# A change to a kernel

A Trainium2 kernel in raw Bass. Each change is traced through the code before it is run; then its result is given, and at the end why.

## The inputs

From the reference program:

~~~python
kernel_name = 'mk_early_fusion_d1_tok_img768_r4_8b5317'
~~~

The reference program's inputs, by name, type and shape:

~~~text
x: float32 [32, 3, 224, 224]
txt: float32 [32, 128, 192]
L0_tok_pl_w: float32 [192, 3, 16, 16]
L0_tok_pl_b: float32 [192]
L0_tok_pl_dw: float32 [192, 1, 3, 3]
L0_tok_pl_pw: float32 [192, 192, 1, 1]
L0_tok_pl_pwb: float32 [192]
L0_tok_pg_w1: float32 [192, 768, 1, 1]
L0_tok_pg_b1: float32 [192]
L0_tok_pg_dw: float32 [192, 1, 3, 3]
L0_tok_pg_pw: float32 [192, 192, 1, 1]
L0_tok_pg_pwb: float32 [192]
L0_tok_pg_w2: float32 [192, 192, 1, 1]
L0_tok_pg_b2: float32 [192]
L0_tok_alpha: float32 [1, 192, 1, 1]
L0_tok_f1_dw: float32 [192, 1, 3, 3]
L0_tok_f1_pw: float32 [192, 192, 1, 1]
L0_tok_f1_pwb: float32 [192]
L0_tok_f2_dw: float32 [192, 1, 3, 3]
L0_tok_f2_pw: float32 [192, 192, 1, 1]
L0_tok_f2_pwb: float32 [192]
L0_tok_f3_dw: float32 [192, 1, 3, 3]
L0_tok_f3_pw: float32 [192, 192, 1, 1]
L0_tok_f3_pwb: float32 [192]
L0_tok_ln_g: float32 [192]
L0_tok_ln_b: float32 [192]
L0_tok_cls: float32 [1, 1, 192]
L0_attn_qw1: float32 [192, 192]
L0_attn_qb1: float32 [192]
L0_attn_qw2: float32 [192, 192]
L0_attn_qb2: float32 [192]
L0_attn_kw1: float32 [192, 192]
L0_attn_kb1: float32 [192]
L0_attn_kw2: float32 [192, 192]
L0_attn_kb2: float32 [192]
L0_attn_vw1: float32 [192, 192]
L0_attn_vb1: float32 [192]
L0_attn_vw2: float32 [192, 192]
L0_attn_vb2: float32 [192]
L0_attn_ln_w: float32 [192]
L0_attn_ln_b: float32 [192]
L0_ffn_w_in: float32 [1024, 192]
L0_ffn_g_in: float32 [192]
L0_ffn_w_out: float32 [192, 512]
L0_ffn_g_out: float32 [512]
~~~

## The kernel

This version passes the check below. Parts that the changes do not touch are left out, as marked.

~~~python
import concourse.bass as bass
from concourse import mybir
from contextlib import ExitStack
F32 = mybir.dt.float32
BF16 = mybir.dt.bfloat16
F16 = mybir.dt.float16
ALU = mybir.AluOpType
ACT = mybir.ActivationFunctionType
AXX = mybir.AxisListType.X
P = 128
D = 192
DB = D - P
IMAGES, SIDE, PATCH, CHANNELS = 32, 14, 16, 3
PAIRS = IMAGES // 2
N_PATCH = SIDE * SIDE
N_TXT = 128
T = 1 + N_PATCH + N_TXT
TILES = 3
ROWS = [P, P, T - 2 * P]
# ... lines 20 to 22 left out
SPAN = 64
# ... lines 24 to 30 left out
PW_ = SIDE + 2
PAD_A = (2 * SIDE + 3) * PW_
PAD_B = PW_ * PW_
# ... lines 34 to 51 left out
PW_G, PW_W2, PW_L = range(3)
# ... lines 53 to 64 stand in the diff
    with ctx:
        def sb(name, shape, dt=F32):
            return ctx.enter_context(nc.sbuf_tensor(name, shape, dt))
        def sem(name):
            return ctx.enter_context(nc.semaphore(name))
# ... lines 70 to 89 left out
        c_ws = sb("c_ws", [P, 10])
        x_sb = sb("x_sb", [P, KC, 2 * N_PATCH])
        padA = [sb(f"padA{i}", [P, PAD_A]) for i in range(3)]
        padB = [sb(f"padB{i}", [P, PAD_B]) for i in range(3)]
# ... lines 94 to 101 left out
        mv_tok = sb("mv_tok", [P, 4, 2])
        rs_tok, nm_tok = sb("rs_tok", [P, 4]), sb("nm_tok", [P, 4])
        h_sb = sb("h_sb", [P, NT, D])
# ... lines 105 to 110 left out
        v_sb = sb("v_sb", [P, TILES, 2, D])
        sc0 = sb("sc0", [P, 2, 2 * P])
        sc1 = sb("sc1", [P, 2, P + ROWS[2]])
        sc2 = sb("sc2", [P, 2, ROWS[2]])
        y_sb = sb("y_sb", [P, NT, D])
        st_a = sb("st_a", [P, NT, 6])
        mv_a = sb("mv_a", [P, NT, 2])
        rs_a, nm_a = sb("rs_a", [P, NT]), sb("nm_a", [P, NT])
        st_y = sb("st_y", [P, NT, 6])
        mv_y = sb("mv_y", [P, NT, 2])
        rs_y, nm_y = sb("rs_y", [P, NT]), sb("nm_y", [P, NT])
        h2 = [sb(f"h2_{i}", [P, NT, D]) for i in range(2)]
# ... lines 123 to 128 stand in the diff
        th = sb("th", [P, HID])
# ... lines 130 to 135 left out
        s2 = sb("s2", [P, 8])
        dq2 = [sb(f"dq2_{i}", [P, 1]) for i in range(2)]
        o_sb = [sb(f"o_sb{i}", [P, D]) for i in range(2)]
# ... lines 139 to 143 left out
        pF = pGT[:, 2 * P:2 * P + D]
        s_early = sem("s_early")
        s_cst = sem("s_cst")
        s_zero = sem("s_zero")
        s_gate = sem("s_gate")
        s_abs = sem("s_abs")
        s_abs2 = sem("s_abs2")
        s_wq = sem("s_wq")
        s_fold = sem("s_fold")
        s_foldev = sem("s_foldev")
        x_loaded = sem("x_loaded")
        emb_full, emb_out = sem("emb_full"), sem("emb_out")
        e_tap, h_tap = sem("e_tap"), sem("h_tap")
        e_mul, h_mul = sem("e_mul"), sem("h_mul")
        e_sum, h_sum = sem("e_sum"), sem("h_sum")
        e_pw, h_pw = sem("e_pw"), sem("h_pw")
        g_act, glob_saved, loc_saved, f1_act = sem("g_act"), sem("glob_saved"), sem("loc_saved"), sem("f1_act")
        h_mixed, r_added = sem("h_mixed"), sem("r_added")
        z_step = sem("z_step")
        z_aff = sem("z_aff")
        tok_h, cls_put, txt_loaded = sem("tok_h"), sem("cls_put"), sem("txt_loaded")
        ln1 = sem("ln1")
        hb_done = sem("hb_done")
        stats_seen = sem("stats_seen")
        x_normed, y_normed, z_normed = sem("x_normed"), sem("y_normed"), sem("z_normed")
        at_full = sem("at_full")
        at_act = sem("at_act")
        v_ready, sc_masked = sem("v_ready"), sem("sc_masked")
        a6 = sem("a6")
        y_scaled, h2_ready = sem("y_scaled"), sem("h2_ready")
        f1s = sem("f1s")
        f_tr1, f_xq, f_in, f_th, f_y = sem("f_tr1"), sem("f_xq"), sem("f_in"), sem("f_th"), sem("f_y")
        f_ss, f_yg, f_s2, f_tr2, f_yq = sem("f_ss"), sem("f_yg"), sem("f_s2"), sem("f_tr2"), sem("f_yq")
        f_o, f_out = sem("f_o"), sem("f_out")
        rs_z, rs_1, rs_o, rs_f, rr_f, rr_h = (sem(x) for x in ("rs_z", "rs_1", "rs_o", "rs_f", "rr_f", "rr_h"))
# ... lines 179 to 184 stand in the diff
        def colB(name, lo=0, hi=P):
            i = 2 * VECTORS.index(name) + 1
            return c_col[lo:hi, i:i + 1]
# ... lines 188 to 192 left out
        def inner_A(t, img):
            lo = (1 + img * (SIDE + 1)) * PW_
            return t[:, lo:lo + SIDE * PW_].rearrange("p (r c) -> p r c", c=PW_)[:, :, 1:1 + SIDE]
        def inner_B(t, lo=0, hi=P):
# ... lines 197 to 199 left out
        def tap_view(t, rows, k):
            lo = (k // 3) * PW_
# ... lines 202 to 205 left out
            return ap.unsqueeze(1).to_broadcast([ap.shape[0], n, D])
# ... lines 207 to 212 stand in the diff
            if layer < F1_:
# ... lines 214 to 228 left out
                  (w_f3[:], f3w), (w_v2[:], v2w), (c_gout[:], gout), (c_mask[:], mask), (c_id[:], ident)]
# ... lines 230 to 236 stand in the diff
        N_ZERO = len(FILL)
        def all_turns(turn):
            for it in range(PAIRS + DEPTH - 1):
                turn(it, it % 2, [0 <= it - k < PAIRS for k in range(DEPTH)])
        block = ctx.enter_context(nc.Block())
        @block.sync
        def _(sp):
            def load_x(pair):
                if not first(pair):
# ... lines 246 to 255 stand in the diff
                    sp.wait_ge(hb_done, b)
                for img in range(2):
                    sp.dma_start(h_sb[ROWS[2]:P, img * TILES + 1, :],
                                 txt[b * 2 + img, 0:P - ROWS[2], :]).then_inc(txt_loaded, 16)
                    sp.dma_start(h_sb[0:ROWS[2], img * TILES + 2, :],
                                 txt[b * 2 + img, P - ROWS[2]:N_TXT, :]).then_inc(txt_loaded, 16)
            def load_cls(b):
                sp.wait_ge(tok_h, (b + 1) * 2)
                for img in range(2):
                    sp.dma_start(h_sb[0:1, img * TILES, :], cls).then_inc(cls_put, 16)
            def turn(it, par, on):
                if on[5]:
                    store(it - 5, 0)
                if on[0]:
                    if not first(it):
                        load_x(it)
# ... lines 272 to 280 stand in the diff
            for dst, src in EARLY:
                sp.dma_start(dst, src).then_inc(s_early, 16)
            load_x(0)
            for dst, src in CONSTS:
                sp.dma_start(dst, src).then_inc(s_cst, 16)
# ... lines 286 to 292 stand in the diff
            def square(i, chunks, dstA, dstB, n, after):
# ... lines 294 to 366 left out
            def scores(a, img):
# ... lines 368 to 370 left out
                at = 0
# ... lines 372 to 378 left out
            def mixed_values(a, i):
# ... lines 380 to 385 left out
                for j, (img, t) in enumerate(parts):
# ... lines 387 to 389 left out
                    elif t == 1:
                        mm(dst, sc1[:, img, 0:P], v_sb[:, 1, img, :], start=True, stop=False)
                        done = mm(dst, sc0[:, img, P:2 * P], v_sb[:, 0, img, :], start=False, stop=True)
                    else:
                        mm(dst, sc2[0:n2, img, :], v_sb[0:n2, 2, img, :], start=True, stop=False)
# ... lines 395 to 438 stand in the diff
            def layer_ready(pair, layer):
# ... lines 440 to 469 left out
            def layer_F3(b, img):
# ... lines 471 to 474 left out
                for t, m in ((0, P), (1, ROWS[2])):
                    lo = t * P
# ... lines 477 to 480 left out
            def weight_totals():
                pe.wait_ge(s_zero, N_ZERO)
                pe.wait_ge(s_abs, 3)
# ... lines 484 to 494 stand in the diff
                    rounded_token_transposes(it - 5, 0)
                if on[4]:
                    mlp_half(it - 4, "qw2", U_Q2, hq)
                if on[5]:
                    ffn_in(it - 5, 0)
                if on[4]:
                    mlp_wide(it - 4, "kw2", U_K2, hk)
                if on[3]:
# ... lines 503 to 515 stand in the diff
                    rounded_token_transposes(it - 5, 1)
# ... lines 517 to 591 left out
                if on[5]:
                    ffn_out(it - 5, 3)
# ... lines 594 to 604 stand in the diff
                    layer_L(it - 1)
# ... lines 606 to 620 left out
        def _(act):
# ... lines 622 to 659 left out
            def mixed_values_out(a, i):
# ... lines 661 to 667 left out
                lo, hi = (img * TILES + t for img, t in parts)
# ... lines 669 to 714 left out
            def round_tokens(f, par, n):
# ... lines 716 to 750 stand in the diff
                for n, (scratch, w) in enumerate(((hb_sb, w_in32[:, 0, :]), (w_g, w_in32[:, 1, :]),
                                                  (h2[0], w_out32[:].rearrange("p a b -> p (a b)")))):
                    go(scratch[:].rearrange("p a b -> p (a b)")[:, 0:w.shape[1]], w, ACT.Abs,
                       accum_out=c_ws[:, n:n + 1]).then_inc(s_abs, 1)
            def glob_out(it):
                base = it * 2 * PWS
                act.wait_ge(e_pw, base + 2 * PW_G + 1)
                go(g2A[:, :], pA[:, 0:2 * N_PATCH], ACT.Gelu, bias=colA("pg_pwb"))
                act.wait_ge(e_pw, base + 2 * PW_G + 2)
# ... lines 760 to 775 left out
            def f1_out(it):
                base = it * 2 * PWS
                act.wait_ge(h_pw, base + 2 * PW_F1 + 1)
# ... lines 779 to 782 left out
            def turn(it, par, on):
                odd = 1 - par
# ... lines 785 to 858 left out
                if on[5]:
                    mean_square(it - 5, 4, odd)
                if on[0]:
                    products(it, G_, range(5, 6))
# ... lines 863 to 869 stand in the diff
                    mlp_out(it - 3, U_V1, hv, "vb1", ACT.Gelu, 0)
                if on[2]:
# ... lines 872 to 878 stand in the diff
                if on[3]:
# ... lines 880 to 882 left out
                if on[5]:
                    round_hidden(it - 5, 4)
                if on[3]:
                    mlp_out(it - 3, U_V1, hv, "vb1", ACT.Gelu, 2)
# ... lines 887 to 894 stand in the diff
                    products(it - 2, F3_, range(6, 7))
# ... lines 896 to 908 left out
                if on[4]:
# ... lines 910 to 916 stand in the diff
                    mlp_out(it - 3, U_K2, k2, "kb2", ACT.Identity, 0)
# ... lines 918 to 927 left out
                    mlp_out(it - 3, U_K2, k2, "kb2", ACT.Identity, 1)
# ... lines 929 to 935 stand in the diff
                if on[3]:
                    mlp_out(it - 3, U_K2, k2, "kb2", ACT.Identity, 2)
# ... lines 938 to 944 stand in the diff
                if on[0]:
# ... lines 946 to 1000 left out
# ... lines 1001 to 1016 stand in the diff
                    v.tensor_scalar(mm_, mx, c2, Q_EPS, ALU.mult, ALU.max).then_inc(f_s2, 1)
# ... lines 1018 to 1024 stand in the diff
            def taps(pair, s, *ks):
                tap, base = taps_at(pair, s)
                pad, acc = padA[min(s, 2)], accA[ACC[s]][:, 1:1 + ROWS_A * SIDE]
                run = pAcc[:, 0:ROWS_A * SIDE]
                for k in ks:
                    if k == 0:
# ... lines 1031 to 1049 left out
                        v.tensor_scalar(grid(run), tap_view(pad, ROWS_A, k), tapcol(s, 0, k), None,
                                        ALU.mult).then_inc(tap, 1)
                    else:
                        dve.wait_ge(tap, base + k)
# ... lines 1054 to 1110 left out
            def input_stats(a):
# ... lines 1112 to 1119 left out
                v.tensor_scalar(rs_a[:, :], mv_a[:, :, 1], LN_EPS, None, ALU.add).then_inc(ln1, 1)
# ... lines 1121 to 1128 left out
            def output_stats(a):
# ... lines 1130 to 1136 left out
                v.tensor_scalar(nm_y[:, :], mv_y[:, :, 0], -1.0, None, ALU.mult)
                v.tensor_scalar(rs_y[:, :], mv_y[:, :, 1], LN_EPS, None, ALU.add).then_inc(a6, 1)
            def hidden_bn(f, par, tiles):
# ... lines 1140 to 1156 stand in the diff
                v.tensor_scalar(rs, mv_f[:, :, 1], LN_EPS, None, ALU.add).then_inc(f1s, 1)
            def token_gain(f, par, tiles):
# ... lines 1159 to 1176 stand in the diff
                dve.wait_ge(rs_f, f + 1)
                v.tensor_tensor(t1, mv_f[:, :, 1], rs, ALU.mult).then_inc(f1s, 1)
                dve.wait_ge(f1s, base + 6)
                v.tensor_tensor(ms, t1, rs, ALU.mult).then_inc(f1s, 1)
                dve.wait_ge(f1s, base + 7)
                v.tensor_scalar(rr, ms, RMS_EPS, None, ALU.add).then_inc(f1s, 1)
            def token_scale_3(f, par):
                rs, t1, ms, rr, c1, mx, mm_, inv, qs, hd, kk, ks = (sm[par][:, j, :] for j in range(12))
                count = [f * F1_STEPS + 8]
                def done(ins):
                    count[0] = count[0] + 1
                    ins.then_inc(f1s, 1)
                    dve.wait_ge(f1s, count[0])
# ... lines 1190 to 1192 left out
                done(v.tensor_scalar(mm_, t1, Q_EPS, None, ALU.max))
                done(v.reciprocal(inv, mm_))
                done(v.tensor_scalar(hd, mm_, c_ws[:, 8:9], None, ALU.mult))
                done(v.scalar_tensor_tensor(kk, hd, 2.0, hd, ALU.mult, ALU.mult))
# ... lines 1197 to 1219 stand in the diff
                m = ROWS[t]
                src = pT[(U_V2 + t) % 2][0:m, 0:2 * D].rearrange("p (i d) -> p i d", i=2)
                v.tensor_tensor(v_sb[0:m, t, :, :], src, wide(row("vb2", m), 2), ALU.add).then_inc(v_ready, 1)
            def scores_out(a, img):
# ... lines 1224 to 1228 left out
                v.tensor_tensor(sc2[0:n2, img, :], src[0:n2, SEAM + n1:SEAM + n1 + n2], c_mask[0:n2, 0:n2],
                                ALU.mult).then_inc(sc_masked, 1)
# ... lines 1231 to 1250 left out
            def turn(it, par, on):
                odd = 1 - par
# ... lines 1253 to 1255 left out
                if on[2]:
# ... lines 1257 to 1263 stand in the diff
                    hidden_round(0, it - 5, 2, odd)
                    hidden_round(1, it - 5, 2, odd)
# ... lines 1266 to 1284 left out
                if on[5]:
                    lifted(it - 5, 3)
                if on[1]:
                    taps(it - 1, L_, 0)
                    taps(it - 1, L_, 1)
# ... lines 1290 to 1303 stand in the diff
# ... lines 1304 to 1320 left out
                if on[4]:
                    token_gain(it - 4, par, range(0, 3))
                if on[2]:
# ... lines 1324 to 1332 stand in the diff
                    if first(it - 1):
# ... lines 1334 to 1342 left out
                if on[2]:
# ... lines 1344 to 1355 stand in the diff
                    token_scale_3(it - 4, par)
                if on[2]:
# ... lines 1358 to 1381 stand in the diff
                if on[4]:
                    gated(it - 4, 0)
# ... lines 1384 to 1393 left out
                if on[2]:
# ... lines 1395 to 1401 stand in the diff
                    hidden_round(0, it - 4, 0, par)
# ... lines 1403 to 1429 left out
                if on[0]:
# ... lines 1431 to 1437 stand in the diff
                    input_bn(it - 2, range(0, 3))
                if on[4]:
                    hidden_round(1, it - 4, 1, par)
# ... lines 1441 to 1487 left out
        def _(pool):
            g = nc.gpsimd
            def root(ap):
# ... lines 1491 to 1504 stand in the diff
                pr = prod[ACC[s] ^ 1]
                if j == 0:
                    pool.wait_ge(muls, made + 1)
                    g.tensor_tensor(pr[:, 0:2, :], pr[:, 0:2, :], pr[:, 2:4, :], ALU.add).then_inc(added, 1)
                elif j == 1:
                    pool.wait_ge(muls, made + 2)
                    g.tensor_tensor(pr[:, 4:6, :], pr[:, 4:6, :], pr[:, 6:8, :], ALU.add).then_inc(added, 1)
                elif j == 2:
                    pool.wait_ge(added, base + 2)
                    g.tensor_tensor(pr[:, 0:2, :], pr[:, 0:2, :], pr[:, 4:6, :], ALU.add).then_inc(added, 1)
                elif j == 3:
                    pool.wait_ge(added, base + 3)
                    g.tensor_tensor(pr[:, 0, :], pr[:, 0, :], pr[:, 1, :], ALU.add).then_inc(added, 1)
                else:
# ... lines 1519 to 1524 left out
                    pool.wait_ge(added, base + 4)
                    g.tensor_tensor(accB[ACC[s]][:, 1:1 + N_PATCH], pr[:, 0, :], pr[:, TAPS - 1, :],
                                    ALU.add).then_inc(added, 1)
            def center(rs, nm, at, after):
                root(rs[:, :]).then_inc(after, 1)
                pool.wait_ge(after, at)
                g.tensor_tensor(nm[:, :], nm[:, :], rs[:, :], ALU.mult).then_inc(after, 1)
# ... lines 1532 to 1537 left out
            def output_gain(f):
                pool.wait_ge(y_normed, (f + 1) * 2)
                g.tensor_tensor(y_sb[:, :, :], y_sb[:, :, :], wide(row("attn_ln_w"), NT),
                                ALU.mult).then_inc(y_scaled, 1)
# ... lines 1542 to 1548 stand in the diff
                pool.wait_ge(tok_h, (c + 1) * 2)
                pool.wait_ge(cls_put, (c + 1) * 32)
                pool.wait_ge(txt_loaded, (c + 1) * 64)
                if not first(c):
                    pool.wait_ge(h2_ready, c)
                g.tensor_tensor(hb_sb[:, :, :], h_sb[:, :, :], wide(row("attn_ln_b"), NT),
                                ALU.add).then_inc(hb_done, 1)
# ... lines 1556 to 1558 left out
            def first_root(f, par):
                pool.wait_ge(f1s, f * F1_STEPS + 3)
                root(sm[par][:, 0, :]).then_inc(rs_f, 1)
            def second_root(f, par):
                pool.wait_ge(f1s, f * F1_STEPS + 8)
                root(sm[par][:, 3, :]).then_inc(rr_f, 1)
            def token_gain(b, t):
                if first(b):
                    pool.wait_ge(s_cst, ALL_CONSTS)
                pool.wait_ge(z_normed, b + 1)
                m = (P, ROWS[2])[t]
                g.tensor_tensor(z_tok[0:m, t, :, :], z_tok[0:m, t, :, :], wide(row("ln_g", m), 2),
                                ALU.mult).then_inc(z_aff, 1)
# ... lines 1572 to 1579 left out
            def turn(it, par, on):
# ... lines 1581 to 1616 left out
                if on[5]:
                    hidden_scale(it - 5, 4)
                    hidden_root(it - 5, 4)
                if on[4]:
                    second_root(it - 4, par)
# ... lines 1622 to 1629 stand in the diff
                    sum_products(it - 2, F3_, 3)
# ... lines 1631 to 1739 left out
~~~

## The check

Each version is built for the chip and then run in the instruction-level simulator with its race detector on. The run must end, and the outputs must be finite and agree with the reference within bounds. A version can fail by a data race, a semaphore race, a deadlock, NaN or inf, wrong values, a read of memory that it has not written, or a refusal by the build. The simulator fills memory that was never written with NaN and refuses most reads of bytes that still belong to an earlier tile.

## Change 1, to the kernel above

~~~diff
--- before.py
+++ after.py
@@ -53,12 +53,30 @@
 PW_F1, PW_F2, PW_F3 = range(3)
 PWS = 3
 NT = 2 * TILES
+NF = NT - 1
+SPARE = ROWS[2] - SPAN
+LEFT = (11, PAIRS - 1)
 F1_STEPS, S2_STEPS, WQ_STEPS, GATE_STEPS = 16, 6, 14, 8
 DEPTH = 7
 def first(pair):
     return pair == 0
 def last(pair):
     return pair == PAIRS - 1
+def tiles_of(f):
+    return NF + (f in LEFT)
+def tile_no(f, n):
+    return f * NF + sum(x < f for x in LEFT) + n
+def last_tile(f):
+    return f, tiles_of(f) - 1
+def left_rows(f):
+    return 2 * SPARE * (f - (LEFT[0] if f > LEFT[0] else -1))
+def rows_of(f, n):
+    return P if n < NF else left_rows(f)
+def stores_of(f, n):
+    return 1 if n not in (2, NF) else 2 if n == 2 else left_rows(f) // SPARE
+TILE_LIST = [(f, n) for f in range(PAIRS) for n in range(tiles_of(f))]
+def stores_before(g, parity):
+    return 16 * sum(stores_of(*TILE_LIST[i]) for i in range(parity, g, 2))
 def build(nc, xt, txt, cls, squares, f3w, v2w, plw, w1w, haar, cols, broads, gout, win, wout, mask,
           ident, out):
     ctx = ExitStack()
@@ -123,6 +141,7 @@
         st_f = sb("st_f", [P, NT, 6])
         mv_f = sb("mv_f", [P, NT, 2])
         sm = [sb(f"sm{i}", [P, 12, NT]) for i in range(2)]
+        left = [sb(f"left{i}", [P, D]) for i in range(2)]
         w_g = sb("w_g", [P, NT, D])
         r1 = sb("r1", [P, NT, 2 * P])
         xq = sb("xq", [P, 2, P], BF16)
@@ -179,6 +198,7 @@
         f_e = sem("f_e")
         r1_ready, r2_ready = sem("r1_ready"), sem("r2_ready")
         stored = [sem("stored0"), sem("stored1")]
+        taken, joined = sem("taken"), sem("joined")
         def colA(name):
             i = 2 * VECTORS.index(name)
             return c_col[:, i:i + 1]
@@ -207,6 +227,8 @@
         def low16(ap):
             h = ap.bitcast(F16)
             return h[:, 0:h.shape[1]:2]
+        def joint(f, par, n):
+            return h2[par][:, n, :] if n < NF else left[f > LEFT[0]][0:left_rows(f), :]
         def tok_cols(t):
             return slice(t * P, t * P + ROWS[t])
         def taps_at(pair, layer):
@@ -230,7 +252,7 @@
         ALL_EARLY, ALL_CONSTS = 16 * len(EARLY), 16 * len(CONSTS)
         Y_UNITS = ((U_Y, ((0, 0), (0, 1))), (U_Y + 1, ((0, 2), (1, 2))), (U_Y + 2, ((1, 0), (1, 1))))
         CELLS = [(img, t, (P, ROWS[2])[t]) for img in range(2) for t in range(2)]
-        FILL = [(t[:], 0.0) for t in (*padA, *padB, h_sb, y_sb, v_sb, sc2, mv_tok, mv_a, mv_y, mv_f, w_g)]
+        FILL = [(t[:], 0.0) for t in (*padA, *padB, *sm, h_sb, y_sb, v_sb, sc2, mv_tok, mv_a, mv_y, mv_f, w_g)]
         FILL += [(t[:, 0:1], 0.0) for t in (*accA, *accB)]
         FILL += [(c_mhalf[:], -0.5)]
         FILL += [(q2[:, 2:4, :], 0.0), (sc0[:, :, SEAM:2 * P], 0.0), (r1[:, :, D:2 * P], MAGIC_H), (c_ones[:], 1.0)]
@@ -246,10 +268,28 @@
                     sp.wait_ge(emb_full, pair * EMBS)
                 sp.dma_start(x_sb[:].rearrange("p k n -> p (k n)"), xt[pair]).then_inc(x_loaded, 16)
             def store(f, n):
-                img, t = n // TILES, n % TILES
-                sp.wait_ge(f_out, f * NT + n + 1)
-                sp.dma_start(out[f * 2 + img, tok_cols(t), :],
-                             o_sb[n % 2][0:ROWS[t], :]).then_inc(stored[n % 2], 16)
+                at = tile_no(f, n) % 2
+                sp.wait_ge(f_out, tile_no(f, n) + 1)
+                if n == NF:
+                    for i in range(left_rows(f) // SPARE):
+                        image = 2 * f + 2 - left_rows(f) // SPARE + i
+                        sp.dma_start(out[image, T - SPARE:T, :],
+                                     o_sb[at][i * SPARE:(i + 1) * SPARE, :]).then_inc(stored[at], 16)
+                elif n == 2:
+                    for img in range(2):
+                        sp.dma_start(out[f * 2 + img, 2 * P:T - SPARE, :],
+                                     o_sb[at][img * SPAN:(img + 1) * SPAN, :]).then_inc(stored[at], 16)
+                else:
+                    img, t = n // TILES, n % TILES
+                    sp.dma_start(out[f * 2 + img, tok_cols(t), :], o_sb[at][:, :]).then_inc(stored[at], 16)
+            def join(f, par):
+                sp.wait_ge(h2_ready, f + 1)
+                lo = left_rows(f) - 2 * SPARE
+                for img in range(2):
+                    sp.dma_start(left[f > LEFT[0]][lo + img * SPARE:lo + (img + 1) * SPARE, :],
+                                 h2[par][SPAN:ROWS[2], 2 + img * TILES, :]).then_inc(taken, 16)
+                sp.wait_ge(taken, (f + 1) * 32)
+                sp.dma_start(h2[par][SPAN:P, 2, :], h2[par][0:SPAN, 2 + TILES, :]).then_inc(joined, 16)
             def load_txt(b):
                 if not first(b):
                     sp.wait_ge(x_normed, b * TILES)
@@ -272,9 +312,13 @@
                 if on[5]:
                     store(it - 5, 1)
                     store(it - 5, 2)
+                if on[4]:
+                    join(it - 4, par)
+                if on[5]:
                     store(it - 5, 3)
-                    store(it - 5, 4)
-                    store(it - 5, 5)
+                    if it - 5 in LEFT:
+                        store(it - 5, 4)
+                    store(*last_tile(it - 5))
                 if on[2]:
                     load_txt(it - 2)
                     load_cls(it - 2)
@@ -286,7 +330,7 @@
             sp.wait_ge(s_zero, N_ZERO)
             all_turns(turn)
             for parity in range(2):
-                sp.wait_ge(stored[parity], 16 * PAIRS * TILES)
+                sp.wait_ge(stored[parity], stores_before(len(TILE_LIST), parity))
         @block.tensor
         def _(pe):
             mm = nc.tensor.matmul
@@ -395,44 +439,44 @@
                         done = mm(dst, sc1[:, img, P:P + n2], v_sb[:, 1, img, :], start=False, stop=True)
                 done.then_inc(at_full, 1)
             def rounded_token_transposes(f, n):
-                m = ROWS[n % TILES]
+                m = rows_of(f, n)
                 if n == 0 and first(f):
                     pe.wait_ge(s_wq, WQ_STEPS)
-                pe.wait_ge(r1_ready, f * NT + n + 1)
+                pe.wait_ge(r1_ready, tile_no(f, n) + 1)
                 if not (first(f) and n == 0):
-                    pe.wait_ge(f_y, (f * NT + n) * 2)
+                    pe.wait_ge(f_y, tile_no(f, n) * 2)
                 if not (first(f) and n < 2):
-                    pe.wait_ge(f_out, f * NT + n - 1)
+                    pe.wait_ge(f_out, tile_no(f, n) - 1)
                 for c in range(2):
                     done = nc.tensor.transpose(pGT16[:, c * P:c * P + m], low16(r1[0:m, n, c * P:(c + 1) * P]),
                                                c_id16[0:m, 0:m])
                 done.then_inc(f_tr1, 1)
             def ffn_in(f, n):
-                m = ROWS[n % TILES]
-                pe.wait_ge(f_xq, f * NT + n + 1)
+                m = rows_of(f, n)
+                pe.wait_ge(f_xq, tile_no(f, n) + 1)
                 if not (first(f) and n < 2):
-                    pe.wait_ge(f_yq, f * NT + n - 1)
+                    pe.wait_ge(f_yq, tile_no(f, n) - 1)
                 for half, dst in ((0, pUP), (1, pGT)):
                     for c in range(2):
                         done = mm(dst[0:m, :], xq[:, c, 0:m], w_in[:, c, half * HID:(half + 1) * HID],
                                   start=c == 0, stop=c == 1)
                 done.then_inc(f_in, 1)
             def rounded_hidden_transposes(f, n):
-                m = ROWS[n % TILES]
-                pe.wait_ge(r2_ready, f * NT + n + 1)
-                if last(f) and n == NT - 1:
-                    pe.wait_ge(f_yq, f * NT + n)
+                m = rows_of(f, n)
+                pe.wait_ge(r2_ready, tile_no(f, n) + 1)
+                if last(f) and n == NF:
+                    pe.wait_ge(f_yq, tile_no(f, n))
                 else:
-                    pe.wait_ge(f_y, (f * NT + n + 2) * 2)
+                    pe.wait_ge(f_y, (tile_no(f, n) + 2) * 2)
                 for c in range(4):
                     done = nc.tensor.transpose(pUP16[:, c * P:c * P + m], low16(r2[0:m, c * P:(c + 1) * P]),
                                                c_id16[0:m, 0:m])
                 done.then_inc(f_tr2, 1)
             def ffn_out(f, n):
-                m = ROWS[n % TILES]
-                pe.wait_ge(f_yq, f * NT + n + 1)
+                m = rows_of(f, n)
+                pe.wait_ge(f_yq, tile_no(f, n) + 1)
                 if not (first(f) and n == 0):
-                    pe.wait_ge(f_out, f * NT + n)
+                    pe.wait_ge(f_out, tile_no(f, n))
                 for c in range(4):
                     done = mm(pF[0:m, :], yq[:, c, 0:m], w_out[:, c, :], start=c == 0, stop=c == 3)
                 done.then_inc(f_o, 1)
@@ -484,11 +528,13 @@
                 mm(pGT[:, 0:3], c_ones[:, :], c_ws[:, 0:3], start=True, stop=True).then_inc(s_abs2, 1)
             def turn(it, par, on):
                 if on[6]:
-                    rounded_hidden_transposes(it - 6, 4)
+                    if it - 6 in LEFT:
+                        rounded_hidden_transposes(it - 6, 4)
                 if on[4]:
                     mlp_wide(it - 4, "qw2", U_Q2, hq)
                 if on[6]:
-                    ffn_out(it - 6, 4)
+                    if it - 6 in LEFT:
+                        ffn_out(it - 6, 4)
                 if on[1]:
                     embed_chunk(it - 1, EMB_GA, range(2, 4))
                 if on[5]:
@@ -503,13 +549,13 @@
                     layer_F3(it - 3, 0)
                     layer_F3(it - 3, 1)
                 if on[6]:
-                    rounded_hidden_transposes(it - 6, 5)
+                    rounded_hidden_transposes(*last_tile(it - 6))
                 if on[1]:
                     embed_chunk(it - 1, EMB_GA, range(4, 6))
                 if on[4]:
                     mlp_half(it - 4, "kw2", U_K2, hk)
                 if on[6]:
-                    ffn_out(it - 6, 5)
+                    ffn_out(*last_tile(it - 6))
                 if on[4]:
                     values(it - 4, 0)
                 if on[5]:
@@ -594,11 +640,13 @@
                 if on[3]:
                     mlp_wide(it - 3, "vw1", U_V1, xT)
                 if on[5]:
-                    rounded_token_transposes(it - 5, 5)
+                    if it - 5 in LEFT:
+                        rounded_token_transposes(it - 5, 5)
                 if on[0]:
                     embed_chunk(it, EMB_GA, range(0, 2))
                 if on[5]:
-                    ffn_in(it - 5, 5)
+                    if it - 5 in LEFT:
+                        ffn_in(it - 5, 5)
                 if on[3]:
                     mlp_half(it - 3, "vw1", U_V1, xT)
                 if on[1]:
@@ -716,35 +764,35 @@
                 if n == 0:
                     act.wait_ge(f1s, (f + 1) * F1_STEPS)
                     if not first(f):
-                        act.wait_ge(f_tr1, f * NT)
-                m = ROWS[n % TILES]
+                        act.wait_ge(f_tr1, tile_no(f, 0))
+                m = rows_of(f, n)
                 go(r1[0:m, n, 0:D], w_g[0:m, n, :], ACT.Copy, scale=sm[par][0:m, 8, n:n + 1],
                    bias=MAGIC_H).then_inc(r1_ready, 1)
             def round_hidden(f, n):
-                m = ROWS[n % TILES]
-                act.wait_ge(f_s2, (f * NT + n + 1) * S2_STEPS)
+                m = rows_of(f, n)
+                act.wait_ge(f_s2, (tile_no(f, n) + 1) * S2_STEPS)
                 go(r2[0:m, :], yg[0:m, :], ACT.Copy, scale=s2[0:m, 6:7], bias=MAGIC_H).then_inc(r2_ready, 1)
             def rounded_hidden(f, n):
-                m = ROWS[n % TILES]
-                act.wait_ge(f_tr2, f * NT + n + 1)
+                m = rows_of(f, n)
+                act.wait_ge(f_tr2, tile_no(f, n) + 1)
                 if not (first(f) and n == 0):
-                    act.wait_ge(f_o, f * NT + n)
+                    act.wait_ge(f_o, tile_no(f, n))
                 src = pUP16[:, 0:4 * P].rearrange("p (c n) -> p c n", c=4)
                 go(yq[:, :, 0:m], src[:, :, 0:m], ACT.Copy, bias=-HALF_BIAS).then_inc(f_yq, 1)
             def rounded_tokens(f, n):
-                m = ROWS[n % TILES]
-                act.wait_ge(f_tr1, f * NT + n + 1)
+                m = rows_of(f, n)
+                act.wait_ge(f_tr1, tile_no(f, n) + 1)
                 src = pGT16[:, 0:2 * P].rearrange("p (c n) -> p c n", c=2)
                 go(xq[:, :, 0:m], src[:, :, 0:m], ACT.Copy, bias=-HALF_BIAS).then_inc(f_xq, 1)
             def gate_tanh(f, n, par):
-                m = ROWS[n % TILES]
-                act.wait_ge(f_in, f * NT + n + 1)
+                m = rows_of(f, n)
+                act.wait_ge(f_in, tile_no(f, n) + 1)
                 go(th[0:m, :], pGT[0:m, :], ACT.Tanh, scale=sm[par][0:m, 9, n:n + 1]).then_inc(f_th, 1)
             def mean_square(f, n, par):
-                m = ROWS[n % TILES]
-                act.wait_ge(f_y, (f * NT + n + 1) * 2)
+                m = rows_of(f, n)
+                act.wait_ge(f_y, (tile_no(f, n) + 1) * 2)
                 go(sq_f[0:m, :], y_f[0:m, :], ACT.Square, accum_out=s2[0:m, 0:1]).then_inc(f_ss, 1)
-                act.wait_ge(f_ss, f * NT + n + 1)
+                act.wait_ge(f_ss, tile_no(f, n) + 1)
                 go(s2[0:m, 1:2], s2[0:m, 0:1], ACT.Copy, scale=sm[par][0:m, 11, n:n + 1], bias=RMS_EPS).then_inc(f_e, 1)
             def weight_sums():
                 act.wait_ge(s_cst, ALL_CONSTS)
@@ -863,7 +911,8 @@
                 if on[2]:
                     products(it - 2, F3_, range(0, 1))
                 if on[5]:
-                    rounded_tokens(it - 5, 5)
+                    if it - 5 in LEFT:
+                        rounded_tokens(it - 5, 5)
                 if on[2]:
                     products(it - 2, F3_, range(1, 2))
                 if on[3]:
@@ -872,7 +921,8 @@
                     products(it - 2, F3_, range(2, 3))
                     products(it - 2, F3_, range(3, 4))
                 if on[5]:
-                    gate_tanh(it - 5, 5, odd)
+                    if it - 5 in LEFT:
+                        gate_tanh(it - 5, 5, odd)
                 if on[2]:
                     products(it - 2, F3_, range(4, 5))
                     products(it - 2, F3_, range(5, 6))
@@ -887,8 +937,10 @@
                 if on[0]:
                     products(it, G_, range(7, 8))
                 if on[5]:
-                    mean_square(it - 5, 5, odd)
-                    rounded_hidden(it - 5, 4)
+                    if it - 5 in LEFT:
+                        mean_square(it - 5, 5, odd)
+                    if it - 5 in LEFT:
+                        rounded_hidden(it - 5, 4)
                 if on[4]:
                     round_tokens(it - 4, par, 0)
                 if on[2]:
@@ -910,7 +962,8 @@
                     gate_tanh(it - 4, 0, par)
                     round_tokens(it - 4, par, 1)
                 if on[5]:
-                    round_hidden(it - 5, 5)
+                    if it - 5 in LEFT:
+                        round_hidden(it - 5, 5)
                 if on[0]:
                     products(it, G_, range(8, 9))
                 if on[3]:
@@ -929,7 +982,7 @@
                 if on[1]:
                     products(it - 1, F1_, range(4, 5))
                 if on[5]:
-                    rounded_hidden(it - 5, 5)
+                    rounded_hidden(*last_tile(it - 5))
                 if on[4]:
                     mean_square(it - 4, 0, par)
                     round_tokens(it - 4, par, 4)
@@ -938,7 +991,8 @@
                 if on[0]:
                     embed_out(it, EMB_GA)
                 if on[4]:
-                    round_tokens(it - 4, par, 5)
+                    if it - 4 in LEFT:
+                        round_tokens(it - 4, par, 5)
                     rounded_tokens(it - 4, 1)
                 if on[2]:
                     token_norm(it - 2)
@@ -1001,16 +1055,16 @@
         def _(dve):
             v = nc.vector
             def hidden_round(j, f, n, par):
-                m = ROWS[n % TILES]
-                base = (f * NT + n) * S2_STEPS
+                m = rows_of(f, n)
+                base = tile_no(f, n) * S2_STEPS
                 ss, e, c2, mx, mm_, inv, qs = (s2[0:m, j:j + 1] for j in range(7))
                 if j == 0:
-                    dve.wait_ge(f_yg, f * NT + n + 1)
+                    dve.wait_ge(f_yg, tile_no(f, n) + 1)
                     if not (first(f) and n == 0):
-                        dve.wait_ge(r2_ready, f * NT + n)
+                        dve.wait_ge(r2_ready, tile_no(f, n))
                     v.tensor_reduce(mx, yg[0:m, :], AXX, ALU.max, apply_absolute_value=True).then_inc(f_s2, 1)
                 elif j == 1:
-                    dve.wait_ge(rr_h, f * NT + n + 1)
+                    dve.wait_ge(rr_h, tile_no(f, n) + 1)
                     v.tensor_scalar(c2, e, sm[par][0:m, 10, n:n + 1], None, ALU.mult).then_inc(f_s2, 1)
                 elif j == 2:
                     dve.wait_ge(f_s2, base + 2)
@@ -1018,7 +1072,7 @@
                 elif j == 3:
                     dve.wait_ge(f_s2, base + 3)
                     v.reciprocal(inv, mm_).then_inc(f_s2, 1)
-                    v.tensor_scalar(dq2[n % 2][0:m, :], mm_, c_ws[0:m, 9:10], None, ALU.mult).then_inc(f_s2, 1)
+                    v.tensor_scalar(dq2[tile_no(f, n) % 2][0:m, :], mm_, c_ws[0:m, 9:10], None, ALU.mult).then_inc(f_s2, 1)
                 else:
                     dve.wait_ge(f_s2, base + 4)
                     v.tensor_scalar(qs, inv, 127.0, c2, ALU.mult, ALU.mult).then_inc(f_s2, 1)
@@ -1140,17 +1194,20 @@
                 if tiles[0] == 0:
                     dve.wait_ge(h2_ready, f + 1)
                 for n in tiles:
-                    m = ROWS[n % TILES]
-                    done = v.bn_stats(st_f[0:m, n, :], h2[par][0:m, n, :])
-                if tiles[-1] == NT - 1:
+                    if n == 2:
+                        dve.wait_ge(joined, (f + 1) * 16)
+                    done = v.bn_stats(st_f[:, n, :], h2[par][:, n, :])
+                if tiles[-1] == 2:
+                    if f in LEFT:
+                        done = v.bn_stats(st_f[0:left_rows(f), NF, :], joint(f, par, NF))
                     done.then_inc(f1s, 1)
             def token_scale_0(f, par):
                 base = f * F1_STEPS
                 rs = sm[par][:, 0, :]
                 dve.wait_ge(f1s, base + 1)
                 dve.sem_inc(stats_seen, 1)
-                for n in range(NT):
-                    m = ROWS[n % TILES]
+                for n in range(tiles_of(f)):
+                    m = rows_of(f, n)
                     done = v.bn_aggr(mv_f[0:m, n, :], st_f[0:m, n, :])
                 done.then_inc(f1s, 1)
                 dve.wait_ge(f1s, base + 2)
@@ -1159,18 +1216,20 @@
                 if tiles[0] == 0:
                     dve.wait_ge(f1s, f * F1_STEPS + 3)
                     if not first(f):
-                        dve.wait_ge(r1_ready, f * NT)
+                        dve.wait_ge(r1_ready, tile_no(f, 0))
+                if tiles[-1] == NF - 1 and f in LEFT:
+                    tiles = range(tiles[0], NT)
                 for n in tiles:
-                    m = ROWS[n % TILES]
-                    done = v.scalar_tensor_tensor(w_g[0:m, n, :], h2[par][0:m, n, :], mv_f[0:m, n, 0:1],
+                    m = rows_of(f, n)
+                    done = v.scalar_tensor_tensor(w_g[0:m, n, :], joint(f, par, n), mv_f[0:m, n, 0:1],
                                                   row("g_in", m), ALU.subtract, ALU.mult)
-                if tiles[-1] == NT - 1:
+                if tiles[-1] >= NF - 1:
                     done.then_inc(f1s, 1)
             def token_scale_1(f, par):
                 base = f * F1_STEPS
                 mx = sm[par][:, 5, :]
                 dve.wait_ge(f1s, base + 4)
-                v.tensor_reduce(mx, w_g[:, :, :], AXX, ALU.max, apply_absolute_value=True).then_inc(f1s, 1)
+                v.tensor_reduce(mx[:, 0:tiles_of(f)], w_g[:, 0:tiles_of(f), :], AXX, ALU.max, apply_absolute_value=True).then_inc(f1s, 1)
             def token_scale_2(f, par):
                 base = f * F1_STEPS
                 rs, t1, ms, rr = (sm[par][:, j, :] for j in range(4))
@@ -1197,23 +1256,24 @@
                 done(v.scalar_tensor_tensor(ks, kk, 1.0 / HID, kk, ALU.mult, ALU.mult))
                 v.scalar_tensor_tensor(qs, inv, 127.0, c1, ALU.mult, ALU.mult).then_inc(f1s, 1)
             def gated(f, n):
-                m = ROWS[n % TILES]
-                dve.wait_ge(f_th, f * NT + n + 1)
+                m = rows_of(f, n)
+                dve.wait_ge(f_th, tile_no(f, n) + 1)
                 v.scalar_tensor_tensor(ya[0:m, :], th[0:m, :], 1.0, pGT[0:m, :], ALU.add,
                                        ALU.mult).then_inc(f_y, 1)
-            def finished(f, n, par):
-                m = ROWS[n % TILES]
-                dve.wait_ge(f_o, f * NT + n + 1)
+            def finished(f, n):
+                m = rows_of(f, n)
+                dve.wait_ge(f_o, tile_no(f, n) + 1)
+                at = tile_no(f, n) % 2
                 if not (first(f) and n < 2):
-                    dve.wait_ge(stored[n % 2], (f * TILES + n // 2) * 16)
-                v.scalar_tensor_tensor(o_sb[n % 2][0:m, :], pF[0:m, :], dq2[n % 2][0:m, :],
-                                       h2[par][0:m, n, :], ALU.mult, ALU.add).then_inc(f_out, 1)
+                    dve.wait_ge(stored[at], stores_before(tile_no(f, n), at))
+                v.scalar_tensor_tensor(o_sb[at][0:m, :], pF[0:m, :], dq2[tile_no(f, n) % 2][0:m, :],
+                                       joint(f, f % 2, n), ALU.mult, ALU.add).then_inc(f_out, 1)
             def lifted(f, n):
-                m = ROWS[n % TILES]
-                dve.wait_ge(f_y, (f * NT + n) * 2 + 1)
+                m = rows_of(f, n)
+                dve.wait_ge(f_y, tile_no(f, n) * 2 + 1)
                 if not (first(f) and n == 0):
-                    dve.wait_ge(f_yg, f * NT + n)
-                    dve.wait_ge(f_ss, f * NT + n)
+                    dve.wait_ge(f_yg, tile_no(f, n))
+                    dve.wait_ge(f_ss, tile_no(f, n))
                 v.tensor_tensor(y_f[0:m, :], ya[0:m, :], pUP[0:m, :], ALU.mult).then_inc(f_y, 1)
             def values_out(a, t):
                 dve.wait_ge(at_full, a * UNITS + U_V2 + t + 1)
@@ -1257,7 +1317,7 @@
                     taps(it - 2, F2_, 0)
                     taps(it - 2, F2_, 1)
                 if on[5]:
-                    finished(it - 5, 1, odd)
+                    finished(it - 5, 1)
                 if on[2]:
                     taps(it - 2, F2_, 2)
                 if on[5]:
@@ -1290,14 +1350,14 @@
                     taps(it - 1, L_, 2)
                     taps(it - 1, L_, 3)
                 if on[5]:
-                    finished(it - 5, 2, odd)
-                if on[4]:
-                    hidden_bn(it - 4, par, range(0, 3))
+                    finished(it - 5, 2)
+                if on[4]:
+                    hidden_bn(it - 4, par, (0, 1, 3))
                 if on[1]:
                     taps(it - 1, L_, 4)
                     taps(it - 1, L_, 5)
                 if on[4]:
-                    hidden_bn(it - 4, par, range(3, 6))
+                    hidden_bn(it - 4, par, (4, 2))
                 if on[5]:
                     hidden_round(0, it - 5, 3, odd)
                     hidden_round(1, it - 5, 3, odd)
@@ -1324,9 +1384,9 @@
                     add_loc(it - 2)
                     taps(it - 2, F3_, 0)
                 if on[5]:
-                    finished(it - 5, 3, odd)
-                if on[4]:
-                    token_gain(it - 4, par, range(3, 6))
+                    finished(it - 5, 3)
+                if on[4]:
+                    token_gain(it - 4, par, range(3, NF))
                 if on[5]:
                     hidden_round(0, it - 5, 4, odd)
                 if on[1]:
@@ -1344,12 +1404,14 @@
                     taps(it - 2, F3_, 1)
                 if on[5]:
                     hidden_round(3, it - 5, 4, odd)
-                    gated(it - 5, 5)
+                    if it - 5 in LEFT:
+                        gated(it - 5, 5)
                 if on[2]:
                     taps(it - 2, F3_, 2)
                 if on[5]:
                     hidden_round(4, it - 5, 4, odd)
-                    lifted(it - 5, 5)
+                    if it - 5 in LEFT:
+                        lifted(it - 5, 5)
                 if on[2]:
                     taps(it - 2, F3_, 3)
                 if on[4]:
@@ -1358,24 +1420,30 @@
                     taps(it - 2, F3_, 4)
                     taps(it - 2, F3_, 5)
                 if on[5]:
-                    finished(it - 5, 4, odd)
+                    if it - 5 in LEFT:
+                        finished(it - 5, 4)
                 if on[2]:
                     taps(it - 2, F3_, 6)
                 if on[5]:
-                    hidden_round(0, it - 5, 5, odd)
-                    hidden_round(1, it - 5, 5, odd)
+                    if it - 5 in LEFT:
+                        hidden_round(0, it - 5, 5, odd)
+                    if it - 5 in LEFT:
+                        hidden_round(1, it - 5, 5, odd)
                 if on[2]:
                     taps(it - 2, F3_, 7)
                 if on[5]:
-                    hidden_round(2, it - 5, 5, odd)
+                    if it - 5 in LEFT:
+                        hidden_round(2, it - 5, 5, odd)
                 if on[2]:
                     taps(it - 2, F3_, 8)
                 if on[5]:
-                    hidden_round(3, it - 5, 5, odd)
+                    if it - 5 in LEFT:
+                        hidden_round(3, it - 5, 5, odd)
                 if on[1]:
                     mix(it - 1)
                 if on[5]:
-                    hidden_round(4, it - 5, 5, odd)
+                    if it - 5 in LEFT:
+                        hidden_round(4, it - 5, 5, odd)
                 if on[1]:
                     taps(it - 1, F1_, 0)
                     taps(it - 1, F1_, 1)
@@ -1395,7 +1463,7 @@
                     token_biased(it - 2, 1)
                     token_stats(it - 2)
                 if on[5]:
-                    finished(it - 5, 5, odd)
+                    finished(*last_tile(it - 5))
                 if on[1]:
                     taps(it - 1, F1_, 5)
                 if on[4]:
@@ -1431,7 +1499,7 @@
                     taps(it, G_, 1)
                 if on[4]:
                     hidden_round(0, it - 4, 1, par)
-                    finished(it - 4, 0, par)
+                    finished(it - 4, 0)
                 if on[0]:
                     taps(it, G_, 2)
                 if on[2]:
@@ -1491,14 +1559,14 @@
                 m, n = ap.shape
                 return g.tensor_tensor(ap, ap, c_mhalf[0:m, 0:n], ALU.pow)
             def hidden_scale(f, n):
-                m = ROWS[n % TILES]
-                pool.wait_ge(f_y, (f * NT + n + 1) * 2)
+                m = rows_of(f, n)
+                pool.wait_ge(f_y, (tile_no(f, n) + 1) * 2)
                 if not (first(f) and n == 0):
-                    pool.wait_ge(r2_ready, f * NT + n)
+                    pool.wait_ge(r2_ready, tile_no(f, n))
                 g.tensor_tensor(yg[0:m, :], y_f[0:m, :], c_gout[0:m, :], ALU.mult).then_inc(f_yg, 1)
             def hidden_root(f, n):
-                pool.wait_ge(f_e, f * NT + n + 1)
-                root(s2[0:ROWS[n % TILES], 1:2]).then_inc(rr_h, 1)
+                pool.wait_ge(f_e, tile_no(f, n) + 1)
+                root(s2[0:rows_of(f, n), 1:2]).then_inc(rr_h, 1)
             def sum_products(pair, s, j):
                 muls, made = muls_at(pair, s)
                 added, base = sums_at(pair, s)
@@ -1542,7 +1610,8 @@
             def output_add(f, par):
                 pool.wait_ge(y_scaled, f + 1)
                 if not first(f) and not first(f - 1):
-                    pool.wait_ge(f_out, (f - 1) * NT)
+                    pool.wait_ge(f_out, tile_no(f - 1, 0))
+                    pool.wait_ge(joined, (f - 1) * 16)
                 g.tensor_tensor(h2[par][:, :, :], y_sb[:, :, :], hb_sb[:, :, :],
                                 ALU.add).then_inc(h2_ready, 1)
             def biased_tokens(c):
@@ -1622,8 +1691,10 @@
                 if on[2]:
                     sum_products(it - 2, F3_, 0)
                 if on[5]:
-                    hidden_root(it - 5, 5)
-                    hidden_scale(it - 5, 5)
+                    if it - 5 in LEFT:
+                        hidden_root(it - 5, 5)
+                    if it - 5 in LEFT:
+                        hidden_scale(it - 5, 5)
                 if on[2]:
                     sum_products(it - 2, F3_, 1)
                     sum_products(it - 2, F3_, 2)
~~~

### Trace

1. Hunks in order.
- Constants: NF=5, SPARE=69-64=5, LEFT=(11,15), and the helpers `tile_no`, `rows_of`, `stores_of`, `stores_before`.
- Buffers and semaphores: two `left` tiles [128,192] fp32, `taken`, `joined`, and `joint`, which selects h2 or left. FILL gains both `sm` tiles.
- SP: `store` is rewritten for joined and left-over tiles. `join` is new and sits between stores 2 and 3. The end waits change.
- PE, ACT and Pool: f*NT+n becomes `tile_no`, row counts become `rows_of`, and tile 5 runs only for f in LEFT.
- DVE: `hidden_bn` order becomes (0,1,3) then (4,2). `token_gain`, `token_scale_1`, `finished` and the dq2/o_sb parity change.
- Pool: `output_add` waits on `tile_no(f-1,0)` and on `joined`.

2. Numbering. tile_no(0,0)=0, tile_no(11,5)=60, tile_no(12,0)=60+1=61, tile_no(15,5)=75+1+5=81. The total is 14*5+2*6=82, with no gap and no repeat. left_rows(0)=10, left_rows(11)=10*12=120, left_rows(12)=10 and left_rows(15)=40, all within 128.

3. Are all output rows written? Tile 2 stores rows 256..319 of each image from o_sb partitions 0..63 and 64..127. At f=11, 24 DMAs have image=24-24+i, that is 0..23. At f=15, image=32-8+i, that is 24..31. Each writes rows 320..324. `join` places image img of pair f at left_rows(f)-10+img*5, so f=0 uses rows 0 and 5, and f=11 uses 110 and 115. The order agrees with the stores, and coverage is complete.

4. Does `join` race with itself? Two DMAs read h2[64:69] of tiles 2 and 5. `sp.wait_ge(taken, (f + 1) * 32)` then precedes the third DMA, which overwrites h2[64:128, 2]. The Trainium skill's DMA page says queue order does not order DMAs and only the full count does. 32 per pair is the full count of both, and no later `taken` DMA is in flight. The third DMA reads partitions 0..63 of tile 5 and writes partitions 64..127 of tile 2, so the two do not overlap.

5. Do readers meet the third DMA? `hidden_bn` takes 0,1,3, then 4, then waits `joined` at (f+1)*16 before tile 2. Tile 5 of h2 has no DVE reader now, because `joint` sends n=5 to `left`. The `left` read follows the same `joined` wait, and that DMA was issued after SP waited for `taken`. All 120 (or 40) rows came from earlier joins, each also waited for. Nothing unwritten is read.

6. Is h2[par] reused too early? `output_add(f)` waits f_out >= tile_no(f-1,0), which covers every tile of f-2. For f=2 that is 5 tiles, and joined >= 16 is join(0). For f=13 it is tile_no(12,0)=61, which includes the left-over tile of 11. The reuse is ordered.

7. `sm` column 5 for ordinary pairs. `token_scale_1` now writes mx only for 0:5, while the later steps use all six columns. The zero fill of `sm` supplies mx=0, and mv_f is also zero filled. The scale is floored by `Q_EPS` before the reciprocal, so the values are finite and no tile uses them. At f=11, w_g[120:128,5] holds the zero fill or absolute weights left by `weight_sums`. It was written, and `rows_of` cuts those rows away. N_ZERO is len(FILL), so it grows by two. The loop that issues the fills is left out.

8. f1s counts. `hidden_bn` increments once (tiles[-1]==2 only in the second call). The aggregate gives 2 and rs gives 3. `token_gain` gives 4: tiles[-1] is 2 in the first call, then 4 or 5 in the second. The reduce gives 5. The total per pair stays 16.

9. stored counts. Tile 2 adds two DMAs, tile 60 adds 24 on parity 0, and tile 81 adds 8 on parity 1. `finished(g)` waits for 16 times every earlier store of its parity. Store g needs f_out of g, so the threshold is the full sum of everything issued and no partial mix can meet it. The final totals are 72*16=1152 and 56*16=896, and the end waits compute the same sums.

10. dq2 parity. With five tiles, (f,4) and (f+1,0) would share n%2=0; using tile_no%2 separates them. After a five-tile pair, `finished(it-5,3)` precedes `hidden_round(0, it-4, 0)` on DVE, and `hidden_round(3, it-4, 0)` first waits `f_s2` at base + 3, which DVE's own rounds 0 to 2 of that tile raise, so slot reuse is ordered by that wait.

11. Does the shorter PE order stall? Ordinary pair: PE skips hidden transposes of (it-6,4), runs token transposes and ffn_in of (it-5,0), then runs `rounded_hidden_transposes(*last_tile(it-6))`. That waits f_y=(g+2)*2, which is `lifted` of (it-5,0) in DVE turn it-1, ahead of `finished(*last_tile(...))`. ffn_in of (it-5,0) needs f_yq through (it-6,3), which is earlier. pair 11: tile 59 waits f_y 122, and tile 60 waits 124, which is tile 61. Last: tile 80 waits 164 (tile 81 lifted), while tile 81 takes the branch f_yq >= 81. No cycle appears.

12. Do single buffers still have an owner? r2: ACT runs `rounded_hidden(*last_tile(it-5))`, which waits f_tr2, before the next pair's mean square and rounding, so r2 has been read. yg: `hidden_scale` waits r2_ready >= g. y_f: `lifted` waits f_yg and f_ss >= g. s2: mean_square(g) waits `lifted(g)`, which follows the earlier tile's hidden rounds on DVE. xq: token transposes of g follow ffn_in of g-1 on PE, and that page states matmuls complete in program order. PSUM: f_y and f_out thresholds keep the same distance in consecutive tile numbers.

13. SP order. DVE runs finished(it-5,2), hidden_bn (which needs joined), then finished(it-5,3). SP runs store 2, join, store 3, which matches. `join` needs h2_ready of it-4, which DVE already waited for before its first bn_stats. The remaining question is `load_x(it)` ahead of `join`, which waits for the embedding of it-1. finished(it-5,3) already needs store(it-5,1), which lies behind load_x, so it must come before that point; the new requirement is only slightly earlier. taps(it-1, G_) start in the preceding DVE turn and PE finishes embedding it-1 in turn it. Some embed lines are left out, so a small doubt remains.

14. Legality. The partition ranges 64:128, 0:64 and 5-row pieces are moved by DMA. Engine operands all start at partition 0, and the m values 120 and 40 are within 128. All six `finished` call sites use the new two-argument form. `left` costs 2*192*4=1536 bytes per partition, and the total cannot be formed.

15. Weighing. No fault was found. The riskiest access is the read of joined tile 2 and `left` on DVE. It is closed by `dve.wait_ge(joined, (f + 1) * 16)` together with SP's wait on `taken`. The residual risk is unseen lines: stale tile counts, or an SP wait that meets `join` too late. The forecast is a pass.

Verdict before the run: it passes the check (chance of passing: 79 in 100).

### Result

The version passed the check.

## Why change 1 passed

A near version deadlocked:

~~~text
DeadlockException: Deadlock detected!
simulate(): machine quiescent with 36 timeline(s) still parked — deadlock:
  core 0 I-10099: parked on SemWait { wait: SyncWait { sync_type: semaphore, id: 155, ant_name: Some("f_o"), wait_mode: sem_ge_imm, wait_value: Some(5), wait_reg: None }, receive_overhead_ns: 11 }
  core 0 I-123: parked on SemWait { wait: SyncWait { sync_type: semaphore, id: 156, ant_name: Some("f_out"), wait_mode: sem_ge_imm, wait_value: Some(5), wait_reg: None }, receive_overhead_ns: 0 }
[cut]
~~~

From that version to this one (the hunks that bear on the fault; 7 others are left out):

~~~diff
--- before.py
+++ after.py
@@ -67,4 +67,6 @@
 def tile_no(f, n):
     return f * NF + sum(x < f for x in LEFT) + n
+def last_tile(f):
+    return f, tiles_of(f) - 1
 def left_rows(f):
     return 2 * SPARE * (f - (LEFT[0] if f > LEFT[0] else -1))
@@ -313,8 +313,11 @@
                     store(it - 5, 1)
                     store(it - 5, 2)
+                if on[4]:
+                    join(it - 4, par)
+                if on[5]:
                     store(it - 5, 3)
-                    store(it - 5, 4)
                     if it - 5 in LEFT:
-                        store(it - 5, 5)
+                        store(it - 5, 4)
+                    store(*last_tile(it - 5))
                 if on[2]:
                     load_txt(it - 2)
@@ -526,9 +529,11 @@
             def turn(it, par, on):
                 if on[6]:
-                    rounded_hidden_transposes(it - 6, 4)
+                    if it - 6 in LEFT:
+                        rounded_hidden_transposes(it - 6, 4)
                 if on[4]:
                     mlp_wide(it - 4, "qw2", U_Q2, hq)
                 if on[6]:
-                    ffn_out(it - 6, 4)
+                    if it - 6 in LEFT:
+                        ffn_out(it - 6, 4)
                 if on[1]:
                     embed_chunk(it - 1, EMB_GA, range(2, 4))
@@ -545,6 +550,5 @@
                     layer_F3(it - 3, 1)
                 if on[6]:
-                    if it - 6 in LEFT:
-                        rounded_hidden_transposes(it - 6, 5)
+                    rounded_hidden_transposes(*last_tile(it - 6))
                 if on[1]:
                     embed_chunk(it - 1, EMB_GA, range(4, 6))
@@ -552,6 +556,5 @@
                     mlp_half(it - 4, "kw2", U_K2, hk)
                 if on[6]:
-                    if it - 6 in LEFT:
-                        ffn_out(it - 6, 5)
+                    ffn_out(*last_tile(it - 6))
                 if on[4]:
                     values(it - 4, 0)
@@ -937,5 +940,6 @@
                     if it - 5 in LEFT:
                         mean_square(it - 5, 5, odd)
-                    rounded_hidden(it - 5, 4)
+                    if it - 5 in LEFT:
+                        rounded_hidden(it - 5, 4)
                 if on[4]:
                     round_tokens(it - 4, par, 0)
@@ -979,6 +983,5 @@
                     products(it - 1, F1_, range(4, 5))
                 if on[5]:
-                    if it - 5 in LEFT:
-                        rounded_hidden(it - 5, 5)
+                    rounded_hidden(*last_tile(it - 5))
                 if on[4]:
                     mean_square(it - 4, 0, par)
@@ -1418,5 +1421,6 @@
                     taps(it - 2, F3_, 5)
                 if on[5]:
-                    finished(it - 5, 4, odd)
+                    if it - 5 in LEFT:
+                        finished(it - 5, 4)
                 if on[2]:
                     taps(it - 2, F3_, 6)
@@ -1460,6 +1464,5 @@
                     token_stats(it - 2)
                 if on[5]:
-                    if it - 5 in LEFT:
-                        finished(it - 5, 5, odd)
+                    finished(*last_tile(it - 5))
                 if on[1]:
                     taps(it - 1, F1_, 5)
~~~

The likeliest break was the order around the fifth tile of a five-tile pair. `rounded_hidden_transposes` waits `f_y` for `(tile_no(f, n) + 2) * 2`. For (0,4) that is 12, so (1,0), tile 5, must already be lifted.

The near version ran these transposes first in PE turn 6, ahead of `ffn_in(it - 5, 0)`, which feeds that tile. PE therefore waited on work queued behind itself. ACT's `rounded_hidden(it - 5, 4)` stood ahead of `gate_tanh(it - 4, 0, par)`, and DVE's `finished(it - 5, 4, odd)` ahead of `gated(it - 4, 0)`, closing the cycle on both.

The message fits: `f_o` at 5 is likely DVE's `finished(0, 4)`, whose `ffn_out(0, 4)` never ran. `f_out` at 5 is likely SP's `store(0, 4)`. The parked PE instruction is cut from the message; the code gives it.

This version runs tile 4 in the early position only `if it - 6 in LEFT`, where a sixth tile follows. Otherwise `rounded_hidden_transposes(*last_tile(it - 6))` comes after `ffn_in` of the next pair, and ACT and DVE make the same move with `last_tile`. The rule is from the code: each engine's queue is in order, so a wait must be met by work not queued behind it.

On a chip. No chip run of this version is shown, and a pass in the simulator leaves that open.

The trace in hindsight. The forecast was right. Step 11 decided it: it found the wait on the next pair's first tile and that PE runs `ffn_in` of that tile first. Its values 122, 124, 164 and 81 recount correctly, as do step 9's 72 and 56 stores. Steps 7 and 12 each have a false detail that changes nothing. Step 7's mx=0 does not hold for pair 13: `sm[1]` was used by pair 11, so by the printed code its sixth column keeps that pair's maximum, which is finite and used by no tile of pair 13. Step 12's "that page" points at the DMA page, the only one named; the statement that matmuls complete in program order is on the skill's TensorE and PSUM pages. Step 11's "ahead of `finished(*last_tile(...))`" rested on a call of `lifted(it - 4, 0)` in left-out lines; step 13's embedding order also rested partly on unseen lines. The pass settles both doubts for the simulator, and the build settles the unformed SBUF total. Step 11 did not set out the ACT half: `rounded_hidden(*last_tile(it - 5))` comes after `gate_tanh(it - 4, 0, par)`.

To carry over. When a change shortens a software pipeline's unit list, recompute which unit each look-ahead wait now names, and check on every engine's queue that the work meeting it is not queued behind that wait.
